# A change to a kernel

A Trainium2 kernel in raw Bass. Each change is traced through the code before it is run; then its result is given, and at the end why.

## The inputs

From the reference program:

~~~python
kernel_name = 'mk_decoder_preln_d2_seqx_r8_6fa470'
~~~

The reference program's inputs, by name, type and shape:

~~~text
x: float32 [16, 64, 128]
ctx_768: float32 [16, 64, 96]
mask_BxS2_bk0: bool [16, 64]
L0_attn_qkv_kernel: float32 [128, 384]
L0_attn_qkv_bias: float32 [1, 384]
L0_xattn_Wq: float32 [128, 128]
L0_xattn_bq: float32 [128]
L0_xattn_Wk: float32 [96, 128]
L0_xattn_bk: float32 [128]
L0_xattn_Wv: float32 [96, 128]
L0_xattn_bv: float32 [128]
L0_ffn_gate_w: float32 [8, 128]
L0_ffn_w1: float32 [8, 128, 128]
L0_ffn_b1: float32 [8, 128]
L0_ffn_w2: float32 [8, 128, 128]
L0_ffn_b2: float32 [8, 128]
L0_ffn_w3: float32 [8, 128, 128]
L0_ffn_b3: float32 [8, 128]
L0_ffn_sw1: float32 [128, 128]
L0_ffn_sb1: float32 [128]
L0_ffn_sw2: float32 [128, 128]
L0_ffn_sb2: float32 [128]
L0_ffn_sw3: float32 [128, 128]
L0_ffn_sb3: float32 [128]
L1_attn_A: float32 [32, 32]
L1_attn_B: float32 [32, 128]
L1_attn_C: float32 [128, 32]
L1_attn_gamma: float32 [128]
L1_attn_beta: float32 [128]
L1_xattn_W_q: float32 [128, 512]
L1_xattn_W_k: float32 [96, 512]
L1_xattn_W_v: float32 [96, 512]
L1_xattn_W_o: float32 [512, 128]
L1_xattn_b_o: float32 [128]
L1_ffn_Wg: float32 [128, 8]
L1_ffn_W1: float32 [8, 128, 256]
L1_ffn_W2: float32 [8, 256, 128]
~~~

## The kernel

This version passes the check below. Parts that the changes do not touch are left out, as marked.

~~~python
import concourse.bass as bass
from concourse import mybir
from contextlib import ExitStack
def decoder_kernel(nc: bass.Bass, w, out):
    fp32 = mybir.dt.float32
    bf16 = mybir.dt.bfloat16
    int32 = mybir.dt.int32
    uint8 = mybir.dt.uint8
    ALU = mybir.AluOpType
    ACT = mybir.ActivationFunctionType
    AX = mybir.AxisListType
    B, S, D = w["x"].shape
    DC = w["ctx_768"].shape[2]
    P = 128
    NT = B * S // P
    N = B * S
    HALF = N // 2
    EPS = 1e-5
# ... lines 19 to 26 stand in the diff
    XATTN1_SCALE = DH1 ** -0.5
    NHP = H1 // 2
    E0 = 8
# ... lines 30 to 32 left out
    NS = 32
# ... lines 34 to 40 left out
    HT = NT // 2
    HB = B // 2
    ctx = ExitStack()
    with ctx:
        def sb(name, shape, dt=fp32):
            return ctx.enter_context(nc.sbuf_tensor(name, shape, dt))
        def sem(name):
            return ctx.enter_context(nc.semaphore(name))
        def per_row(ap, n):
            return ap.unsqueeze(2).broadcast_to([ap.shape[0], ap.shape[1], n])
        def per_col(ap, n):
            return ap.unsqueeze(1).broadcast_to([ap.shape[0], n, ap.shape[1]])
        bank = [ctx.enter_context(nc.psum_tensor(f"bank{i}", [P, 512], fp32)) for i in range(8)]
        X = sb("X", [P, NT, D])
        XN = sb("XN", [P, NT, D])
        XT = sb("XT", [P, N])
# ... lines 57 to 63 left out
        ident = sb("ident", [P, P])
        perm = sb("perm", [P, P], bf16)
        causal = sb("causal", [P, NPAIR, S], bf16)
        onesb = sb("onesb", [P, P], bf16)
        trib = sb("trib", [P, P], bf16)
# ... lines 69 to 75 stand in the diff
        Wv0 = sb("Wv0", [DC, D])
        bv0 = sb("bv0", [P, D])
# ... lines 78 to 98 left out
        KH = Wb[:, 0:N].rearrange("p (c n t) -> p n c t", c=CH, t=GT)
        VH = Wb[:, N:2 * N].rearrange("p (c n t) -> p n c t", c=CH, t=GT)
        QA = Wb[:, 2 * N:4 * N].rearrange("p (n g a) -> p n g a", g=2, a=S)
        masku = sb("masku", [P, N], uint8)
        maskf = sb("maskf", [P, N])
        maskrow = sb("maskrow", [1, N], bf16)
# ... lines 105 to 130 stand in the diff
        E0s = QKVT[:, 1, :]
# ... lines 132 to 150 left out
        add = sb("add", [P, E1], int32)
# ... lines 152 to 157 left out
        qkv_d = [nc.dram_tensor(f"{name}_scratch", [P, N], fp32).ap() for name in ("q", "k", "v")]
        o_d = nc.dram_tensor("o_scratch", [2, P, HALF], fp32).ap()
        def pair_of(name):
            return [sem(f"{name}_a"), sem(f"{name}_b")]
        ld_x = pair_of("ld_x")
        ld_ctx = sem("ld_ctx")
        ld_vecs = sem("ld_vecs")
# ... lines 165 to 174 left out
        c_fill = sem("c_fill")
# ... lines 176 to 181 stand in the diff
        l_root = pair_of("l_root")
        xt_psum = pair_of("xt_psum")
        xt_ready = pair_of("xt_ready")
        prep_psum = sem("prep_psum")
        prep_act = sem("prep_act")
        v0_psum = sem("v0_psum")
        v0_ready = sem("v0_ready")
        mask_ready = sem("mask_ready")
        kv_psum = sem("kv_psum")
        kv_ready = sem("kv_ready")
        kv_dve = sem("kv_dve")
        pow_psum = sem("pow_psum")
        pow_ready = sem("pow_ready")
        p_psum = pair_of("p_psum")
        k_copied = sem("k_copied")
        q_copied = sem("q_copied")
        v_copied = sem("v_copied")
# ... lines 199 to 203 left out
        ld_vh = sem("ld_vh")
# ... lines 205 to 221 stand in the diff
        o_dve = pair_of("o_dve")
# ... lines 223 to 229 stand in the diff
        b_sub = pair_of("b_sub")
# ... lines 231 to 233 left out
        b_trc = pair_of("b_trc")
        b_pv = pair_of("b_pv")
        b_added = pair_of("b_added")
# ... lines 237 to 281 left out
        def half(h):
            return slice(h * HALF, (h + 1) * HALF)
        def tiles(h):
            return slice(h * HT, (h + 1) * HT)
# ... lines 286 to 290 left out
        POWER_OF = {1: (A2, ((A1T, A1), (A1, A1T))), 2: (A4, ((A2T, A2), (A1, A2T), (A2, A2T))),
                    3: (A8, ((A4T, A4), (A4, A4T))), 4: (A16, ((A8T, A8), (A4, A8T), (A8, A8T))),
# ... lines 293 to 299 stand in the diff
            return tile[:, HB:B, :].rearrange("p n (c t) -> p n c t", t=GT)
        SEARCH = BITS // STEP
        @block.sync
        def _(sp):
# ... lines 304 to 315 left out
            sp.dma_start(Wk0[:, :], w["L0_xattn_Wk"]).then_inc(ld_x0, 16)
            sp.dma_start(Wv0[:, :], w["L0_xattn_Wv"]).then_inc(ld_x0, 16)
            sp.dma_start(Wq0[:, :], w["L0_xattn_Wq"]).then_inc(ld_x0, 16)
# ... lines 319 to 331 stand in the diff
            store(2, v_copied, st_v)
# ... lines 333 to 346 left out
            for h in range(2):
                sp.wait_ge(o_act[h], 1)
                sp.wait_ge(o_dve[h], 1)
                sp.dma_start(o_d[h, :, :].rearrange("(c e) (b s) -> e b c s", e=HD, s=S)
                             .rearrange("e b c s -> (e b) c s"), OT2).then_inc(st_o[h], 16)
# ... lines 352 to 359 stand in the diff
                                     ).then_inc(ld_f1, 16)
            for k, (b, t0, n) in enumerate(LAST[:-1]):
                sp.wait_ge(m_done, k + 1)
# ... lines 363 to 365 left out
        def _(pool):
# ... lines 367 to 386 left out
            nc.gpsimd.memset(trib[:, :], 1.0).then_inc(c_fill, 1)
# ... lines 388 to 430 stand in the diff
                    pool.wait_ge(b_added[h], 1)
# ... lines 432 to 537 left out
            weigh_probs(6)
# ... lines 539 to 545 stand in the diff
            def fill(n):
# ... lines 547 to 557 left out
            def keys_values1(j):
                h, i = j // 8, (j % 8) // 2
                if j == 0:
                    pe.wait_ge(ld_x0, 80)
                    pe.wait_ge(mask_ready, 2)
                    pe.wait_ge(pow_ready, 1)
                    pe.wait_ge(q_copied, 1)
# ... lines 565 to 571 stand in the diff
                    pe.wait_ge(f_h, 2 * (E0 + 1))
                if j >= 12:
                    pe.wait_ge(kv_ready, j - 5)
# ... lines 575 to 580 left out
            pe.wait_ge(c_warm, 1)
# ... lines 582 to 588 stand in the diff
            pe.wait_ge(c_wp, 1)
            pe.wait_ge(prep_act, 1)
# ... lines 591 to 612 left out
            def values0(h):
                pe.wait_ge(q_copied, 2)
                pe.wait_ge(v_copied, 2)
                for t in range(HT):
                    last = mm(bank[6 + h][:, t * P:(t + 1) * P], CTXT[:, (HT * h + t) * P:(HT * h + t + 1) * P],
# ... lines 618 to 711 stand in the diff
                pe.wait_ge(b_trc[h], 1)
                pe.wait_ge(v0_ready, 2)
# ... lines 714 to 720 stand in the diff
                pe.wait_ge(xt_ready[h], 3)
# ... lines 722 to 919 left out
            keys_values1(2)
# ... lines 921 to 984 stand in the diff
            weigh_values(15)
# ... lines 986 to 1141 left out
        def _(act):
# ... lines 1143 to 1147 left out
            for q in range(BQ):
                act.dma_start(Apow[q * NS:(q + 1) * NS, 0, q * NS:(q + 1) * NS], w["L1_attn_A"]
                              ).then_inc(ld_ssm, 16)
# ... lines 1151 to 1160 stand in the diff
            def by_head(bank_i):
                return bank[bank_i][:, :].rearrange("p (n h t) -> p n h t", h=CH, t=GT)
# ... lines 1163 to 1175 stand in the diff
            def ssm_operands():
                act.wait_ge(prep_psum, 4)
                act.wait_ge(c_fill, 4)
                AF(BT[:, :], bank[2][:, 0:NS], ACT.Copy)
                for q in range(BQ):
                    rows = slice(q * NS, (q + 1) * NS)
# ... lines 1182 to 1186 left out
            def keys_values1(j):
                h, i = j // 8, (j % 8) // 2
                act.wait_ge(kv_psum, j + 1)
                dst = K1T[:, i, half(h)] if j % 2 == 0 else V1[:, HT * h + i, :]
                AF(dst, bank[kv_bank(j)][:, :], ACT.Copy).then_inc(kv_ready, 1)
            def widen_keys(a):
                act.wait_ge(c_heads, 1)
                act.wait_ge(ld_kh, 16)
                AF(early(KB[:, a, :, :]), KH[:, 0:HB, :, :], ACT.Copy, scale=pairs[:, a:a + 1]).then_inc(kb_early, 1)
# ... lines 1196 to 1214 stand in the diff
                AF(Apow[:, first:first + n, :], bank[7][:, 0:n * P].rearrange("p (a n) -> p a n", a=n), ACT.Copy
                   ).then_inc(pow_ready, 1)
            def exponentials(n):
                act.wait_ge(a_sub, n + 1)
                AF(Es[:, n % 3, :], Es[:, n % 3, :], ACT.Exp, scale=ATTN_SCALE).then_inc(a_exp, 1)
            def copy_probs(n):
# ... lines 1221 to 1227 stand in the diff
                    act.wait_ge(st_o[0], 16)
                for part in range(2 if h == 1 else 1):
                    act.wait_ge(o_psum[h], part + 1)
# ... lines 1231 to 1249 stand in the diff
            def gate_copy(h):
                act.wait_ge(g_combt[h], 1)
                AF(combT[:, half(h)], bank[7][0:E0 + 1, :], ACT.Copy).then_inc(g_combc[h], 1)
# ... lines 1253 to 1308 left out
# ... lines 1309 to 1365 stand in the diff
# ... lines 1366 to 1485 left out
        def _(dve):
            V = nc.vector
            steps = [0]
            def then(ins):
                steps[0] += 1
                ins.then_inc(v_step, 1)
                dve.wait_ge(v_step, steps[0])
# ... lines 1493 to 1505 left out
            def ln_apply(n, h):
                dve.wait_ge(l_root[h], n + 1 if n < 4 else n + 2)
                if n >= 1:
                    dve.wait_ge(xt_ready[h], n)
                for t in range(h * HT, (h + 1) * HT):
                    V.tensor_scalar(XN[:, t, :], X[:, t, :], mv[:, t, 0:1], rs[:, 0, t:t + 1], ALU.subtract, ALU.mult
                                    ).then_inc(xn_ready[h], 1)
# ... lines 1513 to 1530 left out
# ... lines 1531 to 1545 stand in the diff
                dve.wait_ge(mask_ready, 1)
                dve.wait_ge(prep_act, 3)
                V.tensor_tensor(CTXTM, CTXT[:, :], CTXTM, ALU.mult).then_inc(mask_ready, 1)
# ... lines 1549 to 1560 left out
            def widen_keys(a):
                dve.wait_ge(c_heads, 1)
                dve.wait_ge(ld_kh, 16)
                V.tensor_scalar(early(KB[:, a, :, :]), KH[:, 0:HB, :, :], pairs[:, a:a + 1], None, ALU.mult
                                ).then_inc(kb_early, 1)
            def widen_queries():
                dve.wait_ge(ld_qh, 16)
                V.tensor_scalar(early(QA[:, :, 0, :]), QH[:, 0:HB, :, :], evens[:, 0:1], None, ALU.mult).then_inc(qa_early, 1)
            def value_blocks(g):
                dve.wait_ge(v2_psum, g + 1)
# ... lines 1571 to 1601 stand in the diff
                for g2 in range(2):
                    last = V.tensor_copy(
                        OT2[:, :, S // 2:S].rearrange("p c (q g t) -> p q g c t", q=4, g=2)[:, :, g2, :, :],
                        bank[7][0:S, :].rearrange("p (q g c t) -> p q g c t", q=4, g=2, c=CH)[:, :, g2, :, :])
# ... lines 1606 to 1616 stand in the diff
            def cross0_prob(h):
# ... lines 1618 to 1620 left out
                then(V.reciprocal(sm[:, NT + h, 2, 0:4], sm[:, NT + h, 1, 0:4]))
# ... lines 1622 to 1628 stand in the diff
# ... lines 1629 to 1767 left out
            def add_last():
                e = E1 - 1
                for k, (b, t0, n) in enumerate(LAST):
                    dve.wait_ge(m_down, 2 * e + k + 1)
                    for t in range(t0, t0 + n):
                        last = V.scalar_tensor_tensor(X[:, t, :], bank[b][:, (t - t0) * P:(t - t0 + 1) * P],
                                                      rt[:, 9, t, e:e + 1], X[:, t, :], ALU.mult, ALU.add)
# ... lines 1775 to 1826 stand in the diff
# ... lines 1827 to 1944 left out
~~~

## The check

Each version is built for the chip and then run in the instruction-level simulator with its race detector on. The run must end, and the outputs must be finite and agree with the reference within bounds. A version can fail by a data race, a semaphore race, a deadlock, NaN or inf, wrong values, a read of memory that it has not written, or a refusal by the build. The simulator fills memory that was never written with NaN and refuses most reads of bytes that still belong to an earlier tile. The race detector takes semaphore waits and drains, with what follows from them, as order. Queue order serves between TensorE's matmuls and transposes, except in the row-tile case below; on another engine it does not order a compute instruction's write after an earlier compute instruction's read, whatever the distance. It also counts as data races, when nothing orders them, two engines on one PSUM bank and 32-partition quadrant, reads included; two matmuls from different row tiles of one tiling mode into one bank and quadrant; and two Pool instructions in which different Q7 cores both read or both write the same 16 partitions, the cores being counted from each operand's start partition. A wait on an engine's compute instruction covers its earlier compute instructions. Most reads of SBUF or PSUM bytes last written under another tensor's name are refused, padding included.

## Change 1, to the kernel above

~~~diff
--- before.py
+++ after.py
@@ -19,8 +19,10 @@
     CH, HD = 16, 8
     GT = S // CH
     NPAIR = S // (2 * GT)
-    VW = 2 * HD + 1
-    VN = 2 * VW
+    VW = HD + 1
+    NP4 = 4
+    NM = B // 2
+    NU = B
     ATTN_SCALE = 1.0 / (2.0 * D) ** 0.5
     XATTN0_SCALE = 1.0 / float(D) ** 0.5
     H1, DH1 = 8, 64
@@ -69,7 +71,7 @@
         em8 = sb("em8", [P, NT, E0])
         jconst = sb("jconst", [P, NC, E1], int32)
         vecs = sb("vecs", [31, P])
-        cols = sb("cols", [P, 31])
+        cols = sb("cols", [P, 34])
         Wp = sb("Wp", [P, 3, D])
         Wq0 = sb("Wq0", [P, D])
         Wk0 = sb("Wk0", [DC, D])
@@ -105,26 +107,27 @@
         CTXTM = maskf[0:DC, :]
         QKVT = sb("QKVT", [P, 3, N])
         big = sb("big", [P, 16 * N])
-        KB = big[:, 8 * N:].rearrange("p (a n k) -> p a n k", a=NPAIR, k=S)
+        KB = big[:, 8 * N:12 * N].rearrange("p (a n k) -> p a n k", a=NP4, k=S)
         K1T = big[:, 0:4 * N].rearrange("p (a n) -> p a n", n=N)
         V1 = big[:, 4 * N:8 * N].rearrange("p (t n) -> p t n", t=NT)
         ys = big[:, 8 * N:].rearrange("p (e t d) -> p e t d", e=E1, d=D)
+        VD = big[:, 13 * N:14 * N].rearrange("p (n c t) -> p n c t", c=CH, t=GT)
+        biases = big[0:3, 14 * N:14 * N + P]
         V2 = sb("V2", [P, CH, S])
         QH = V2[:, :, :].rearrange("p c s -> p (c s)").rearrange("p (c n t) -> p n c t", c=CH, t=GT)
-        VB = B * NPAIR * VW
+        VB = NM * CH * 2 * VW
         VP = VB
-        att = sb("att", [P, VP + 2 * N])
-        Vb = att[:, 0:VB].rearrange("p (b q r v) -> p b q r v", b=B, r=2, v=VW)
+        att = sb("att", [P, 4 * N])
+        Vb = att[:, 0:VB].rearrange("p (m h n v) -> p m h n v", m=NM, n=2, v=VW)
         Opos = att[:, VP:VP + N].rearrange("p (h a e b) -> p h a e b", h=2, a=NPAIR, e=HD)
-        VD = att[:, VP:VP + 2 * N].rearrange("p (n r a) -> p n r a", r=2, a=S)
-        OT2 = att[0:S, VP + N:VP + 2 * N].rearrange("p (c s) -> p c s", s=S)
+        OT2 = big[0:S, 12 * N:13 * N].rearrange("p (c s) -> p c s", s=S)
         OT = sb("OT", [P, N])
-        pairs = sb("pairs", [P, NPAIR])
+        pairs = sb("pairs", [P, NP4])
         evens = sb("evens", [P, 2])
-        mx0 = sb("mx0", [P, B, NPAIR])
+        mx0 = sb("mx0", [P, NU, NPAIR])
         Es = sb("Es", [P, 3, 512])
         PTs = sb("PTs", [P, 2, 512])
-        rO = sb("rO", [P, B, NPAIR])
+        rO = sb("rO", [P, NU, NPAIR])
         K0T = sb("K0T", [P, N])
         V0 = sb("V0", [P, NT, D])
         Q0T = QKVT[:, 0, :]
@@ -176,6 +179,9 @@
         c_heads = sem("c_heads")
         c_wp = sem("c_wp")
         c_misc = sem("c_misc")
+        c_bias = sem("c_bias")
+        vd_early = sem("vd_early")
+        vd_late = sem("vd_late")
         v_step = sem("v_step")
         xn_ready = pair_of("xn_ready")
         l_var = pair_of("l_var")
@@ -205,17 +211,17 @@
         kb_early = sem("kb_early")
         kb_late = sem("kb_late")
         qa_early = sem("qa_early")
-        vd_pool = sem("vd_pool")
-        vd_act = sem("vd_act")
         v2_psum = sem("v2_psum")
         vb_act = sem("vb_act")
         vb_dve = sem("vb_dve")
         a_scores = sem("a_scores")
+        a_max = sem("a_max")
         a_sub = sem("a_sub")
         a_exp = sem("a_exp")
         a_tr = sem("a_tr")
         a_trc = sem("a_trc")
         a_pv = sem("a_pv")
+        a_inv = sem("a_inv")
         a_norm = sem("a_norm")
         o_psum = pair_of("o_psum")
         o_act = pair_of("o_act")
@@ -223,7 +229,6 @@
         st_o = pair_of("st_o")
         ld_o = pair_of("ld_o")
         x_psum = pair_of("x_psum")
-        x_added = pair_of("x_added")
         b_q = pair_of("b_q")
         b_qc = pair_of("b_qc")
         b_scores = pair_of("b_scores")
@@ -293,7 +298,7 @@
                     5: (A32T, ((A16, A16T),)), 6: (A48T, ((A16, A32T),))}
         SHIFTS = (((1, A1T), (2, A2T), (3, A3T)), ((4, A4T), (8, A8T), (12, A12T)), ((16, A16T), (32, A32T), (48, A48T)))
         def kv_bank(j):
-            return 2 + j % 4 if j < 4 else 1 + j % 2 if j < 8 else j % 4
+            return 2 + j % 4 if j < 4 else j % 2 if j < 8 else j % 4
         def early(tile):
             return tile[:, 0:HB, :].rearrange("p n (c t) -> p n c t", t=GT)
         def late(tile):
@@ -319,13 +324,13 @@
             sp.dma_start(Wk1[:, :], w["L1_xattn_W_k"]).then_inc(ld_x0, 16)
             sp.dma_start(Wv1[:, :], w["L1_xattn_W_v"]).then_inc(ld_x0, 16)
             def by_head(s):
-                return qkv_d[s].rearrange("(c e) (h x) -> e h c x", e=HD, x=S).rearrange("e h c x -> (e h) c x")
+                return qkv_d[s].rearrange("(h e) (c x) -> e c h x", e=HD, x=S).rearrange("e c h x -> (e c) h x")
             def store(s, copied, stored):
                 sp.wait_ge(copied, 2)
-                sp.dma_start(qkv_d[s], QKVT[:, s, :]).then_inc(stored, 16)
+                sp.dma_start(by_head(s), QKVT[:, s, :].rearrange("p (h x) -> p h x", x=S)).then_inc(stored, 16)
             def load(s, stored, dst, loaded):
                 sp.wait_ge(stored, 16)
-                sp.dma_start(dst.rearrange("p (c x) -> p c x", x=S), by_head(s)).then_inc(loaded, 16)
+                sp.dma_start(dst, qkv_d[s]).then_inc(loaded, 16)
             store(1, k_copied, st_k)
             store(0, q_copied, st_q)
             load(1, st_k, Wb[:, 0:N], ld_kh)
@@ -352,8 +357,8 @@
                 sp.wait_ge(st_o[h], 16)
                 sp.dma_start(OT[:, half(h)], o_d[h, :, :]).then_inc(ld_o[h], 16)
                 if h == 0:
-                    sp.wait_ge(a_scores, B)
-                    sp.wait_ge(v2_psum, 4)
+                    sp.wait_ge(a_scores, NU)
+                    sp.wait_ge(v2_psum, 2)
                     sp.dma_start(W1b, w["L1_ffn_W1"].rearrange("e d f -> d e f")).then_inc(ld_f1, 16)
                     for e in range(E1):
                         sp.dma_start(W2b[:, e, :, :], w["L1_ffn_W2"][e, :, :].rearrange("(k p) d -> p k d", p=P)
@@ -388,43 +393,43 @@
             nc.gpsimd.iota(jconst[:, :, :], pattern=[[1, NC], [0, E1]], base=1, channel_multiplier=0).then_inc(c_misc, 1)
             nc.gpsimd.memset(onesb[:, :], 1.0).then_inc(c_misc, 1)
             pool.wait_ge(c_ident, 1)
-            nc.gpsimd.tensor_copy(perm[:, :].rearrange("k (g c t) -> k g c t", g=2, c=CH),
-                                  ident[:, :].rearrange("k (g t c) -> k g c t", g=2, c=CH)).then_inc(c_misc, 1)
+            for u2 in range(2):
+                rows = slice(u2 * S, (u2 + 1) * S)
+                for g2 in range(2):
+                    pool.wait_ge(c_misc, 2 + 2 * u2 + g2)
+                    nc.gpsimd.tensor_copy(perm[rows, g2 * S:(g2 + 1) * S].rearrange("k (c t) -> k c t", c=CH),
+                                          ident[rows, rows].rearrange("k (t c) -> k c t", c=CH)).then_inc(c_misc, 1)
             for e in range(E0):
                 nc.gpsimd.memset(em8[:, :, e], float(e - E0)).then_inc(c_misc, 1)
             nc.gpsimd.memset(comb[:, :, E0], 1.0).then_inc(c_misc, 1)
             pool.wait_ge(c_fill, 4)
             for g2 in range(2):
-                pool.wait_ge(c_misc, 4 + E0 + g2)
+                pool.wait_ge(c_misc, 7 + E0 + g2)
                 part = causal[g2 * S:(g2 + 1) * S, :, :].rearrange("p a (c t) -> p a c t", t=GT)
                 nc.gpsimd.affine_select(out=part, in_=part, compare_op=ALU.is_ge, fill=-1.0e38, base=0,
                                         pattern=[[0, NPAIR], [-1, CH], [-CH, GT]], channel_multiplier=1).then_inc(c_misc, 1)
-            pool.wait_ge(c_misc, 4 + E0 + 2)
+            pool.wait_ge(c_misc, 7 + E0 + 2)
             nc.gpsimd.affine_select(out=trib[:, :], in_=trib[:, :], compare_op=ALU.is_gt, fill=0.0, base=0,
                                     pattern=[[1, P]], channel_multiplier=-1).then_inc(c_misc, 1)
             for p2 in range(2):
-                pool.wait_ge(c_misc, 4 + E0 + 3 + p2)
-                nc.gpsimd.memset(Vb[p2 * S:(p2 + 1) * S, :, :, p2, 2 * HD], 1.0).then_inc(c_misc, 1)
-            pool.wait_ge(c_misc, 4 + E0 + 2 + 1 + 2)
+                pool.wait_ge(c_misc, 7 + E0 + 3 + p2)
+                nc.gpsimd.memset(Vb[p2 * S:(p2 + 1) * S, :, :, p2, HD], 1.0).then_inc(c_misc, 1)
+            pool.wait_ge(c_misc, 7 + E0 + 2 + 1 + 2)
             pool.wait_ge(c_heads, 1)
             pool.wait_ge(ld_kh, 16)
-            nc.gpsimd.tensor_scalar(early(KB[:, NPAIR - 1, :, :]), KH[:, 0:HB, :, :],
-                                    pairs[:, NPAIR - 1:NPAIR], None, ALU.mult).then_inc(kb_early, 1)
-            pool.wait_ge(kb_early, NPAIR)
             def widen_keys(a):
                 nc.gpsimd.tensor_scalar(late(KB[:, a, :, :]), KH[:, HB:B, :, :], pairs[:, a:a + 1], None, ALU.mult
                                         ).then_inc(kb_late, 1)
                 pool.wait_ge(kb_late, a + 1)
-            pool.wait_ge(ld_vh, 16)
-            nc.gpsimd.tensor_copy(VD[:, :, 0, :].rearrange("p n (c t) -> p n c t", t=GT), VH).then_inc(vd_pool, 1)
-            pool.wait_ge(vd_pool, 1)
-            for a in range(NPAIR):
+            for a in range(NP4):
                 widen_keys(a)
             pool.wait_ge(ld_qh, 16)
             for g2 in range(2):
                 nc.gpsimd.tensor_scalar(late(QA[:, :, g2, :]), QH[:, HB:B, :, :], evens[:, g2:g2 + 1], None, ALU.mult
                                         ).then_inc(kb_late, 1)
-                pool.wait_ge(kb_late, NPAIR + 1 + g2)
+                pool.wait_ge(kb_late, NP4 + 1 + g2)
+            pool.wait_ge(ld_vh, 16)
+            nc.gpsimd.tensor_copy(VD[:, HB:B, :, :], VH[:, HB:B, :, :]).then_inc(vd_late, 1)
             def add_part(h, e, t):
                 i = (E0 + 1) * h + e
                 if e == 0 and t == 0:
@@ -539,7 +544,7 @@
             weigh_probs(7)
             root(6, 0)
             root(6, 1)
-        C_MISC = 4 + E0 + 2 + 1 + 2
+        C_MISC = 7 + E0 + 2 + 1 + 2
         @block.tensor
         def _(pe):
             mm = nc.tensor.matmul
@@ -565,7 +570,7 @@
                     pe.wait_ge(v_copied, 1)
                     pe.wait_ge(k_copied, 2)
                 if j == 4:
-                    pe.wait_ge(a_sub, 15)
+                    pe.wait_ge(a_sub, 14)
                 if 6 <= j < 8:
                     pe.wait_ge(kv_ready, j - 3)
                 if j == 8:
@@ -582,7 +587,10 @@
             fill(16)
             pe.wait_ge(c_ident, 1)
             pe.wait_ge(ld_vecs, 128)
-            nc.tensor.transpose(bank[4][:, 0:31], vecs[:, :], ident[0:31, 0:31]).then_inc(prep_psum, 1)
+            pe.wait_ge(c_bias, 1)
+            nc.tensor.transpose(bank[4][:, 0:31], vecs[:, :], ident[0:31, 0:31])
+            nc.tensor.transpose(bank[4][:, 31:34], biases[:, :], ident[0:3, 0:3]
+                                ).then_inc(prep_psum, 1)
             transpose_xn(0, 0, 0)
             fill(3)
             transpose_xn(0, 1, 1)
@@ -618,94 +626,106 @@
                               Wv0[:, :], start=True, stop=True)
                 last.then_inc(v0_psum, 1)
             def transpose_values(g):
-                if g == 0:
-                    pe.wait_ge(vd_pool, 1)
-                    pe.wait_ge(vd_act, 1)
-                if g == 2:
-                    pe.wait_ge(v0_ready, 2)
+                pe.wait_ge(v0_ready, 2)
+                pe.wait_ge((vd_early, vd_late)[g], 1)
                 for i in range(4):
-                    last = nc.tensor.transpose(bank[4 + g][:, i * P:(i + 1) * P],
-                                               VD[:, 4 * g + i, :, :].rearrange("p r a -> p (r a)"), ident[:, :])
+                    n = 2 * (4 * g + i)
+                    last = nc.tensor.transpose(bank[6 + g][:, i * P:(i + 1) * P], VD[:, n:n + 2, :, :].rearrange("p n c t -> p (n c t)"), ident[:, :])
                 last.then_inc(v2_psum, 1)
-            def scores(n):
-                if n == 0:
+            def scores(m):
+                if m == 0:
                     pe.wait_ge(c_misc, C_MISC)
                     pe.wait_ge(prep_act, 5)
-                    pe.wait_ge(pow_ready, 1)
-                if n == 2:
+                if m == 1:
                     pe.wait_ge(kv_ready, 2)
                     pe.wait_ge(kv_dve, 2)
-                if n == HB:
-                    pe.wait_ge(kb_late, NPAIR + 2)
-                if n >= 3:
-                    pe.wait_ge(a_sub, n - 2)
-                dst = bank[n % 3]
-                mm(dst[:, :], perm[:, :], causal[:, :, :].rearrange("p a k -> p (a k)"), start=True, stop=False)
-                if n == 0:
-                    pe.wait_ge(kb_early, NPAIR)
+                if m == NM // 2:
+                    pe.wait_ge(kb_late, NP4 + 2)
+                if m >= 2:
+                    pe.wait_ge(a_sub, 2 * m - 2)
+                for u2 in range(2):
+                    rows = slice(u2 * S, (u2 + 1) * S)
+                    mm(bank[2 * (m % 2) + u2][:, :], perm[rows, :], causal[rows, :, :].rearrange("p a k -> p (a k)"),
+                       start=True, stop=False, skip_group_check=True)
+                if m == 0:
+                    pe.wait_ge(kb_early, NP4)
                     pe.wait_ge(qa_early, 2)
-                mm(dst[:, :], QA[:, n, :, :].rearrange("p g a -> p (g a)"), KB[:, :, n, :], start=False, stop=True).then_inc(a_scores, 1)
-            def transpose_probs(n):
-                pe.wait_ge(a_exp, n + 1)
-                if n >= 1:
-                    pe.wait_ge(a_trc, n)
-                for p4 in range(4):
-                    last = nc.tensor.transpose(bank[3][:, p4 * P:(p4 + 1) * P],
-                                               Es[:, n % 3, p4 * P:(p4 + 1) * P], ident[:, :])
+                for n2 in range(2):
+                    for u2 in range(2):
+                        rows, n = slice(u2 * S, (u2 + 1) * S), 2 * m + n2
+                        dst = bank[2 * (m % 2) + u2][:, :].rearrange("p (a n k) -> p a n k", n=2, k=S)
+                        last = mm(dst[:, :, n2, :], QA[rows, n, :, :].rearrange("p g a -> p (g a)"), KB[rows, :, n, :],
+                                  start=False, stop=True, skip_group_check=True)
+                        if n2 == 1:
+                            last.then_inc(a_scores, 1)
+            def transpose_probs(u):
+                pe.wait_ge(a_exp, u + 1)
+                if u >= 1:
+                    pe.wait_ge(a_trc, u)
+                else:
+                    pe.wait_ge(kv_ready, 2)
+                for p4 in range(NP4):
+                    last = nc.tensor.transpose(bank[4][:, p4 * P:(p4 + 1) * P],
+                                               Es[:, u % 3, p4 * P:(p4 + 1) * P], ident[:, :])
                 last.then_inc(a_tr, 1)
-            def weigh_values(n):
-                pe.wait_ge(a_trc, n + 1)
-                if n == 0:
-                    pe.wait_ge(vb_act, 4)
-                    pe.wait_ge(vb_dve, 4)
-                if n >= 2:
-                    pe.wait_ge(a_norm, n - 1)
-                for p4 in range(4):
-                    first = (4 * n + p4) * 2 * VW
-                    last = mm(bank[4 + n % 2][:, p4 * VN:(p4 + 1) * VN],
-                              PTs[:, n % 2, p4 * P:(p4 + 1) * P], att[:, first:first + VN], start=True, stop=True)
+            def weigh_values(u):
+                pe.wait_ge(a_trc, u + 1)
+                if u == 0:
+                    pe.wait_ge(vb_act, 2)
+                if u == HB:
+                    pe.wait_ge(vb_dve, 2)
+                if u >= 2:
+                    pe.wait_ge(a_norm, u - 1)
+                if u == 9:
+                    pe.wait_ge(o_act[0], 1)
+                for p4 in range(NP4):
+                    for g2 in range(2):
+                        head = (u % 2) * 2 * NP4 + 2 * p4 + g2
+                        last = mm(bank[5 + u % 2][g2 * S:(g2 + 1) * S, p4 * 2 * VW:(p4 + 1) * 2 * VW],
+                                  PTs[:, u % 2, p4 * P + g2 * S:p4 * P + (g2 + 1) * S],
+                                  Vb[:, u // 2, head, :, :].rearrange("p n v -> p (n v)"), start=True, stop=True)
                 last.then_inc(a_pv, 1)
             def outputs_by_feature(h):
                 pe.wait_ge(a_norm, HB * (h + 1))
                 if h == 0:
                     pe.wait_ge(pow_ready, 1 + len(POWER_OF))
                 for pair in range(NPAIR):
-                    last = nc.tensor.transpose(bank[((6, 7), (0, 3))[h][pair // 4]][0:S, (pair % 4) * P:(pair % 4 + 1) * P],
+                    last = nc.tensor.transpose(bank[((6, 7), (2, 3))[h][pair // 4]][0:S, (pair % 4) * P:(pair % 4 + 1) * P],
                                                Opos[:, h, pair, :, :].rearrange("p e b -> p (e b)"), ident[:, :])
                     if pair % 4 == 3:
                         last.then_inc(o_psum[h], 1)
             def power(r):
                 pe.wait_ge(pow_ready, r)
                 if r == 1:
-                    pe.wait_ge(vb_dve, 4)
+                    pe.wait_ge(vb_dve, 2)
                 for k, (a, b) in enumerate(POWER_OF[r][1]):
                     last = mm(bank[7][:, k * P:(k + 1) * P], Apow[:, a, :], Apow[:, b, :], start=True, stop=True)
                 last.then_inc(pow_psum, 1)
             def outputs_by_token(h):
                 pe.wait_ge(ld_o[h], 16)
                 if h == 0:
-                    pe.wait_ge(o_act[0], 1)
+                    pe.wait_ge(o_dve[0], 1)
                 else:
-                    pe.wait_ge(b_added[0], 1)
+                    pe.wait_ge(a_norm, NU)
                 for t in range(HT):
-                    last = nc.tensor.transpose(bank[6][:, t * P:(t + 1) * P],
+                    last = nc.tensor.transpose(bank[7 - h][:, t * P:(t + 1) * P],
                                                OT[:, (h * HT + t) * P:(h * HT + t + 1) * P], ident[:, :])
                 last.then_inc(x_psum[h], 1)
             def cross0_q(h):
                 pe.wait_ge(xt_ready[h], 2)
-                mm(bank[6][:, :], Wq0[:, :], XT[:, half(h)], start=True, stop=True).then_inc(b_q[h], 1)
+                mm(bank[7 - h][:, :], Wq0[:, :], XT[:, half(h)], start=True, stop=True).then_inc(b_q[h], 1)
             def cross0_scores(h):
                 pe.wait_ge(b_qc[h], 1)
                 pe.wait_ge(prep_act, 5)
                 for i in range(HB):
                     u, o, r, b = i // 4, (i // 2) % 2, i % 2, h * HB + i
-                    last = mm(bank[6][o * S:(o + 1) * S, (2 * u + r) * S:(2 * u + r + 1) * S],
+                    last = mm(bank[7 - h][o * S:(o + 1) * S, (2 * u + r) * S:(2 * u + r + 1) * S],
                               Q0T[:, b * S:(b + 1) * S], K0T[:, b * S:(b + 1) * S], start=True, stop=True)
                 last.then_inc(b_scores[h], 1)
             def cross0_transpose(h):
                 pe.wait_ge(b_prob[h], 1)
                 for u in range(2):
-                    last = nc.tensor.transpose(bank[6][:, u * P:(u + 1) * P],
+                    last = nc.tensor.transpose(bank[7 - h][:, u * P:(u + 1) * P],
                                                E0s[:, h * HALF + u * P:h * HALF + (u + 1) * P], ident[:, :])
                 last.then_inc(b_tr[h], 1)
             def cross0_values(h):
@@ -714,7 +734,7 @@
                 for i in range(HB):
                     u, o, r, t = i // 4, (i // 2) % 2, i % 2, i // 2
                     first = h * HALF + 2 * P + u * P + o * S
-                    last = mm(bank[6][r * S:(r + 1) * S, t * P:(t + 1) * P], E0s[r * S:(r + 1) * S, first:first + S],
+                    last = mm(bank[7 - h][r * S:(r + 1) * S, t * P:(t + 1) * P], E0s[r * S:(r + 1) * S, first:first + S],
                               V0[r * S:(r + 1) * S, h * HT + t, :], start=True, stop=True)
                 last.then_inc(b_pv[h], 1)
             def gate(h):
@@ -921,64 +941,54 @@
             keys_values1(3)
             scores(0)
             scores(1)
+            transpose_values(0)
+            transpose_probs(0)
+            transpose_probs(1)
             scores(2)
+            weigh_values(0)
+            transpose_probs(2)
+            weigh_values(1)
+            transpose_values(1)
+            transpose_probs(3)
             scores(3)
-            transpose_values(0)
-            transpose_values(1)
-            transpose_values(2)
-            transpose_probs(0)
-            scores(4)
-            transpose_probs(1)
-            transpose_values(3)
-            scores(5)
-            scores(6)
-            transpose_probs(2)
-            weigh_values(0)
-            power(1)
-            weigh_values(1)
-            transpose_probs(3)
             weigh_values(2)
             transpose_probs(4)
+            weigh_values(3)
+            power(1)
             power(2)
-            scores(7)
-            weigh_values(3)
-            power(3)
             transpose_probs(5)
+            scores(4)
             weigh_values(4)
             transpose_probs(6)
+            weigh_values(5)
+            power(3)
+            transpose_probs(7)
             power(4)
-            scores(8)
-            weigh_values(5)
-            scores(9)
+            scores(5)
+            weigh_values(6)
+            transpose_probs(8)
             power(5)
-            transpose_probs(7)
-            weigh_values(6)
             weigh_values(7)
             power(6)
-            transpose_probs(8)
+            transpose_probs(9)
+            scores(6)
+            weigh_values(8)
             outputs_by_feature(0)
-            scores(10)
-            scores(11)
-            scores(12)
-            transpose_probs(9)
-            scores(13)
             transpose_probs(10)
-            weigh_values(8)
+            transpose_probs(11)
+            scores(7)
             weigh_values(9)
-            transpose_probs(11)
+            weigh_values(10)
+            transpose_probs(12)
             outputs_by_token(0)
-            scores(14)
-            scores(15)
-            weigh_values(10)
             weigh_values(11)
-            transpose_probs(12)
+            transpose_probs(13)
             transpose_xn(1, 0, 7)
-            transpose_probs(13)
             cross0_q(0)
             weigh_values(12)
             cross0_scores(0)
+            transpose_probs(14)
             weigh_values(13)
-            transpose_probs(14)
             transpose_probs(15)
             weigh_values(14)
             cross0_transpose(0)
@@ -1151,10 +1161,13 @@
                 act.dma_start(Cn[:, q, :], w["L1_attn_C"]).then_inc(ld_ssm, 16)
             act.dma_start(Bn[:, :], w["L1_attn_B"]).then_inc(ld_ssm, 16)
             act.wait_ge(ld_qkv, 16)
-            AF(Wp[:, :, :].rearrange("d s (c e) -> d c s e", e=HD),
+            AF(Wp[:, :, :].rearrange("d s (e c) -> d c s e", e=HD),
                Wqkv[:, :].rearrange("d (c s e) -> d c s e", s=3, e=HD), ACT.Copy).then_inc(c_wp, 1)
+            act.wait_ge(ld_vecs, 128)
+            AF(biases[:, :].rearrange("s (e c) -> s e c", c=CH), vecs[0:3, :].rearrange("s (c e) -> s e c", e=HD), ACT.Copy
+               ).then_inc(c_bias, 1)
             act.wait_ge(prep_psum, 1)
-            AF(cols[:, :], bank[4][:, 0:31], ACT.Copy).then_inc(prep_act, 1)
+            AF(cols[:, :], bank[4][:, 0:34], ACT.Copy).then_inc(prep_act, 1)
             copy_xt(0, 0, 0)
             copy_xt(0, 1, 1)
             act.wait_ge(prep_act, 1)
@@ -1163,13 +1176,13 @@
             def head_rows(s, h):
                 return QKVT[:, s, :].rearrange("p (h n t) -> p n h t", h=CH, t=GT)[:, h * HB:(h + 1) * HB, :, :]
             act.wait_ge(p_psum[0], 1)
-            AF(head_rows(1, 0), by_head(2), ACT.Identity, bias=cols[:, 1:2]).then_inc(k_copied, 1)
+            AF(head_rows(1, 0), by_head(2), ACT.Identity, bias=cols[:, 32:33]).then_inc(k_copied, 1)
             act.wait_ge(p_psum[1], 1)
-            AF(head_rows(1, 1), by_head(5), ACT.Identity, bias=cols[:, 1:2]).then_inc(k_copied, 1)
+            AF(head_rows(1, 1), by_head(5), ACT.Identity, bias=cols[:, 32:33]).then_inc(k_copied, 1)
             act.wait_ge(p_psum[0], 3)
-            AF(head_rows(2, 0), by_head(4), ACT.Identity, bias=cols[:, 2:3]).then_inc(v_copied, 1)
+            AF(head_rows(2, 0), by_head(4), ACT.Identity, bias=cols[:, 33:34]).then_inc(v_copied, 1)
             act.wait_ge(p_psum[1], 3)
-            AF(head_rows(2, 1), by_head(7), ACT.Identity, bias=cols[:, 2:3]).then_inc(v_copied, 1)
+            AF(head_rows(2, 1), by_head(7), ACT.Identity, bias=cols[:, 33:34]).then_inc(v_copied, 1)
             def context(h):
                 act.wait_ge(prep_psum, 2 + h)
                 AF(CTXT[:, half(h)], bank[h][0:DC, :], ACT.Copy).then_inc(prep_act, 1)
@@ -1196,19 +1209,16 @@
             def widen_queries():
                 act.wait_ge(ld_qh, 16)
                 AF(early(QA[:, :, 1, :]), QH[:, 0:HB, :, :], ACT.Copy, scale=evens[:, 1:2]).then_inc(qa_early, 1)
-            def widen_values():
+            def align_values():
                 act.wait_ge(ld_vh, 16)
-                AF(VD[:, :, 1, :].rearrange("p n (c t) -> p n c t", t=GT), VH, ACT.Copy).then_inc(vd_act, 1)
+                AF(VD[:, 0:HB, :, :], VH[:, 0:HB, :, :], ACT.Copy).then_inc(vd_early, 1)
             def value_blocks(g):
                 act.wait_ge(v2_psum, g + 1)
                 act.wait_ge(c_misc, C_MISC)
                 for r in range(2):
                     rows = slice(r * S, (r + 1) * S)
-                    for g2 in range(2):
-                        last = AF(Vb[rows, 4 * g:4 * g + 4, :, r, g2 * HD:(g2 + 1) * HD],
-                                  bank[4 + g][rows, :].rearrange("p (n e q r g) -> p n q r g e", n=4, e=HD, r=2, g=2
-                                                                 )[:, :, :, r, g2, :], ACT.Copy)
-                    last.then_inc(vb_act, 1)
+                    AF(Vb[rows, 4 * g:4 * g + 4, :, r, 0:HD],
+                       bank[6 + g][rows, :].rearrange("p (m h e) -> p m h e", m=4, e=HD), ACT.Copy).then_inc(vb_act, 1)
             def power(r):
                 act.wait_ge(pow_psum, r)
                 first, n = POWER_OF[r][0], len(POWER_OF[r][1])
@@ -1221,7 +1231,7 @@
                 act.wait_ge(a_tr, n + 1)
                 if n >= 2:
                     act.wait_ge(a_pv, n - 1)
-                AF(PTs[:, n % 2, :], bank[3][:, :], ACT.Copy).then_inc(a_trc, 1)
+                AF(PTs[:, n % 2, :], bank[4][:, :], ACT.Copy).then_inc(a_trc, 1)
             def outputs_by_feature(h):
                 act.wait_ge(o_psum[h], 1)
                 if h == 1:
@@ -1231,19 +1241,19 @@
                     for g2 in range(2):
                         last = AF(OT2[:, :, part * (S // 2):(part + 1) * (S // 2)].rearrange(
                             "p c (q g t) -> p q g c t", q=4, g=2)[:, :, g2, :, :],
-                            bank[((6, 7), (0, 3))[h][part]][0:S, :].rearrange(
+                            bank[((6, 7), (2, 3))[h][part]][0:S, :].rearrange(
                                 "p (q g c t) -> p q g c t", q=4, g=2, c=CH)[:, :, g2, :, :], ACT.Copy)
                     last.then_inc((o_act, o_dve)[part][h], 1)
             def cross0_q(h):
                 act.wait_ge(b_q[h], 1)
-                AF(Q0T[:, half(h)], bank[6][:, :], ACT.Identity, bias=cols[:, 3:4]).then_inc(b_qc[h], 1)
+                AF(Q0T[:, half(h)], bank[7 - h][:, :], ACT.Identity, bias=cols[:, 3:4]).then_inc(b_qc[h], 1)
             def cross0_exp(h):
                 act.wait_ge(b_sub[h], 1)
                 e = E0s[:, h * HALF:h * HALF + 2 * P]
                 AF(e, e, ACT.Exp, scale=XATTN0_SCALE).then_inc(b_exp[h], 1)
             def cross0_copy(h):
                 act.wait_ge(b_tr[h], 1)
-                AF(E0s[:, h * HALF + 2 * P:(h + 1) * HALF], bank[6][:, 0:2 * P], ACT.Copy).then_inc(b_trc[h], 1)
+                AF(E0s[:, h * HALF + 2 * P:(h + 1) * HALF], bank[7 - h][:, 0:2 * P], ACT.Copy).then_inc(b_trc[h], 1)
             def gate_exp(h):
                 act.wait_ge(g_sub[h], 1)
                 AF(rt[:, 1, tiles(h), :], rt[:, 1, tiles(h), :], ACT.Exp).then_inc(g_exp[h], 1)
@@ -1309,57 +1319,55 @@
             context(1)
             ssm_operands()
             keys0(0)
-            widen_keys(4)
-            widen_keys(5)
-            widen_keys(6)
+            widen_keys(0)
+            widen_keys(1)
             keys0(1)
             widen_queries()
-            widen_values()
             keys_values1(0)
             keys_values1(2)
+            align_values()
             exponentials(0)
             exponentials(1)
+            value_blocks(0)
+            copy_probs(0)
             exponentials(2)
-            copy_probs(0)
-            value_blocks(0)
-            value_blocks(2)
             copy_probs(1)
             exponentials(3)
+            copy_probs(2)
             exponentials(4)
-            copy_probs(2)
-            power(1)
+            copy_probs(3)
             exponentials(5)
-            copy_probs(3)
             copy_probs(4)
             exponentials(6)
+            power(1)
             power(2)
+            copy_probs(5)
+            exponentials(7)
+            copy_probs(6)
+            exponentials(8)
             power(3)
-            copy_probs(5)
-            copy_probs(6)
+            copy_probs(7)
             power(4)
-            exponentials(7)
-            exponentials(8)
+            exponentials(9)
+            copy_probs(8)
             power(5)
-            copy_probs(7)
+            exponentials(10)
             power(6)
-            exponentials(9)
-            outputs_by_feature(0)
-            copy_probs(8)
-            exponentials(10)
             copy_probs(9)
             exponentials(11)
+            outputs_by_feature(0)
+            copy_probs(10)
             exponentials(12)
-            copy_probs(10)
+            copy_probs(11)
             exponentials(13)
-            copy_probs(11)
             copy_probs(12)
+            exponentials(14)
+            copy_probs(13)
             copy_xt(1, 0, 7)
             cross0_q(0)
-            copy_probs(13)
-            exponentials(14)
             exponentials(15)
+            copy_probs(14)
             cross0_exp(0)
-            copy_probs(14)
             copy_probs(15)
             cross0_copy(0)
             outputs_by_feature(1)
@@ -1531,15 +1539,15 @@
             for h in range(2):
                 ln_apply(0, h)
             dve.wait_ge(c_ident, 1)
-            heads = ident[:, :].rearrange("p (e a g) -> p e a g", e=HD, g=2)
-            then(V.tensor_reduce(pairs[:, :], heads.rearrange("p e a g -> p a e g"), AX.XY, ALU.add))
-            V.tensor_reduce(evens[:, :], heads.rearrange("p e a g -> p g e a"), AX.XY, ALU.add).then_inc(c_heads, 1)
+            then(V.tensor_reduce(pairs[:, :], ident[:, :].rearrange("p (u a x) -> p a u x", u=2, a=NP4), AX.XY, ALU.add))
+            V.tensor_reduce(evens[:, :], ident[:, :].rearrange("p (y g e) -> p g y e", g=2, e=HD), AX.XY, ALU.add
+                            ).then_inc(c_heads, 1)
             for h in range(2):
                 dve.wait_ge(prep_act, 1)
                 dve.wait_ge(p_psum[h], 2)
                 V.tensor_scalar(QKVT[:, 0, :].rearrange("p (h n t) -> p n h t", h=CH, t=GT)[:, h * HB:(h + 1) * HB, :, :],
                                 bank[3 + 3 * h][:, :].rearrange("p (n h t) -> p n h t", h=CH, t=GT),
-                                cols[:, 0:1], None, ALU.add).then_inc(q_copied, 1)
+                                cols[:, 31:32], None, ALU.add).then_inc(q_copied, 1)
             def mask_context():
                 dve.wait_ge(ld_bv, 32)
                 V.tensor_copy(maskf[:, :], masku[:, :]).then_inc(mask_ready, 1)
@@ -1571,31 +1579,32 @@
                 dve.wait_ge(c_misc, C_MISC)
                 for r in range(2):
                     rows = slice(r * S, (r + 1) * S)
-                    for g2 in range(2):
-                        last = V.tensor_copy(Vb[rows, 4 * g:4 * g + 4, :, r, g2 * HD:(g2 + 1) * HD],
-                                             bank[4 + g][rows, :].rearrange("p (n e q r g) -> p n q r g e", n=4, e=HD, r=2,
-                                                                            g=2)[:, :, :, r, g2, :])
-                    last.then_inc(vb_dve, 1)
-            def normalise(n):
-                dve.wait_ge(a_pv, n + 1)
-                o = bank[4 + n % 2][:, 0:4 * VN].rearrange("p (q v) -> p q v", q=4)[:, :, 0:2 * VW]
-                o = o.rearrange("p q (r v) -> p q r v", r=2)
-                then(V.reciprocal(rO[:, n, :].rearrange("p (q r) -> p q r", r=2), o[:, :, :, 2 * HD]))
-                inv = rO[:, n, :].rearrange("p (q r) -> p q r", r=2)
-                for g2 in range(2):
-                    rows = slice(g2 * S, (g2 + 1) * S)
-                    last = V.tensor_tensor(
-                        Opos[rows, n // HB, :, :, n % HB].rearrange("p (q r) e -> p q r e", r=2),
-                        o[rows, :, :, g2 * HD:(g2 + 1) * HD],
-                        inv[rows, :, :].unsqueeze(3).broadcast_to([S, 4, 2, HD]), ALU.mult)
-                last.then_inc(a_norm, 1)
-            def subtract_max(n):
-                dve.wait_ge(a_scores, n + 1)
-                s = bank[n % 3][:, :].rearrange("p (a s) -> p a s", s=S)
-                then(V.tensor_reduce(mx0[:, n, :], s, AX.X, ALU.max))
-                if n >= 3:
-                    dve.wait_ge(a_tr, n - 2)
-                V.tensor_tensor(Es[:, n % 3, :].rearrange("p (a s) -> p a s", s=S), s, per_row(mx0[:, n, :], S),
+                    V.tensor_copy(Vb[rows, 4 * g:4 * g + 4, :, r, 0:HD],
+                                  bank[6 + g][rows, :].rearrange("p (m h e) -> p m h e", m=4, e=HD)).then_inc(vb_dve, 1)
+            def weights(u):
+                return bank[5 + u % 2][:, 0:NP4 * 2 * VW].rearrange("p (a n v) -> p a n v", n=2, v=VW)
+            def inverse(u):
+                dve.wait_ge(a_pv, u + 1)
+                V.reciprocal(rO[:, u, :].rearrange("p (a n) -> p a n", n=2), weights(u)[:, :, :, HD]).then_inc(a_inv, 1)
+            def normalise(u):
+                dve.wait_ge(a_inv, u + 1)
+                m, u2 = u // 2, u % 2
+                first = 2 * (m % (NM // 2))
+                V.tensor_tensor(
+                    Opos[:, m // (NM // 2), u2 * NP4:(u2 + 1) * NP4, :, first:first + 2].rearrange("p a e n -> p a n e"),
+                    weights(u)[:, :, :, 0:HD],
+                    rO[:, u, :].rearrange("p (a n) -> p a n", n=2).unsqueeze(3).broadcast_to([P, NP4, 2, HD]), ALU.mult
+                    ).then_inc(a_norm, 1)
+            def row_max(u):
+                dve.wait_ge(a_scores, u + 1)
+                V.tensor_reduce(mx0[:, u, :], bank[u % 4][:, :].rearrange("p (a s) -> p a s", s=S), AX.X, ALU.max
+                                ).then_inc(a_max, 1)
+            def subtract_max(u):
+                dve.wait_ge(a_max, u + 1)
+                if u >= 3:
+                    dve.wait_ge(a_tr, u - 2)
+                V.tensor_tensor(Es[:, u % 3, :].rearrange("p (a s) -> p a s", s=S),
+                                bank[u % 4][:, :].rearrange("p (a s) -> p a s", s=S), per_row(mx0[:, u, :], S),
                                 ALU.subtract).then_inc(a_sub, 1)
             def outputs_by_feature(h):
                 dve.wait_ge(o_psum[h], 2)
@@ -1606,11 +1615,11 @@
                 last.then_inc(o_dve[h], 1)
             def add_attention(h):
                 dve.wait_ge(x_psum[h], 1)
-                then(V.tensor_tensor(X[:, tiles(h), :], bank[6][:, :].rearrange("p (t d) -> p t d", d=D),
+                then(V.tensor_tensor(X[:, tiles(h), :], bank[7 - h][:, :].rearrange("p (t d) -> p t d", d=D),
                                      X[:, tiles(h), :], ALU.add))
             def cross0_sub(h):
                 dve.wait_ge(b_scores[h], 1)
-                s = bank[6][:, 0:2 * P].rearrange("p (a s) -> p a s", s=S)
+                s = bank[7 - h][:, 0:2 * P].rearrange("p (a s) -> p a s", s=S)
                 e = E0s[:, h * HALF:h * HALF + 2 * P].rearrange("p (a s) -> p a s", s=S)
                 then(V.tensor_reduce(sm[:, NT + h, 0, 0:4], s, AX.X, ALU.max))
                 V.tensor_tensor(e, s, per_row(sm[:, NT + h, 0, 0:4], S), ALU.subtract).then_inc(b_sub[h], 1)
@@ -1622,7 +1631,7 @@
                 V.tensor_tensor(e, e, per_row(sm[:, NT + h, 2, 0:4], S), ALU.mult).then_inc(b_prob[h], 1)
             def cross0_add(h):
                 dve.wait_ge(b_pv[h], 1)
-                V.tensor_tensor(X[:, tiles(h), :], bank[6][:, :].rearrange("p (t d) -> p t d", d=D),
+                V.tensor_tensor(X[:, tiles(h), :], bank[7 - h][:, :].rearrange("p (t d) -> p t d", d=D),
                                 X[:, tiles(h), :], ALU.add).then_inc(b_added[h], 1)
                 dve.wait_ge(b_added[h], 1)
             def gate_sub(h):
@@ -1775,52 +1784,81 @@
                     last.then_inc(m_done, 1)
             mask_context()
             cross0_v()
-            widen_keys(0)
-            widen_keys(1)
             widen_keys(2)
             widen_keys(3)
             widen_queries()
             values1(1)
             values1(3)
+            row_max(0)
+            row_max(1)
             subtract_max(0)
             subtract_max(1)
+            row_max(2)
+            row_max(3)
             subtract_max(2)
             subtract_max(3)
+            row_max(4)
+            inverse(0)
+            subtract_max(4)
+            normalise(0)
+            row_max(5)
+            inverse(1)
+            subtract_max(5)
+            normalise(1)
             value_blocks(1)
-            value_blocks(3)
-            subtract_max(4)
-            subtract_max(5)
-            normalise(0)
+            row_max(6)
+            inverse(2)
             subtract_max(6)
-            normalise(1)
             normalise(2)
+            row_max(7)
+            inverse(3)
+            subtract_max(7)
             normalise(3)
+            row_max(8)
+            inverse(4)
+            subtract_max(8)
+            normalise(4)
             mask_row()
-            normalise(4)
-            subtract_max(7)
-            subtract_max(8)
+            row_max(9)
+            inverse(5)
+            subtract_max(9)
             normalise(5)
-            subtract_max(9)
+            row_max(10)
+            inverse(6)
+            subtract_max(10)
             normalise(6)
+            row_max(11)
+            inverse(7)
+            subtract_max(11)
             normalise(7)
+            row_max(12)
+            inverse(8)
+            subtract_max(12)
+            normalise(8)
             outputs_by_feature(0)
-            subtract_max(10)
-            subtract_max(11)
-            subtract_max(12)
+            row_max(13)
+            inverse(9)
             subtract_max(13)
-            normalise(8)
             normalise(9)
+            row_max(14)
+            inverse(10)
+            subtract_max(14)
+            normalise(10)
             add_attention(0)
             ln_moments(1, 0)
-            subtract_max(14)
-            ln_apply(1, 0)
-            normalise(10)
+            row_max(15)
+            inverse(11)
             subtract_max(15)
             normalise(11)
+            ln_apply(1, 0)
+            inverse(12)
+            inverse(13)
             normalise(12)
+            normalise(13)
             cross0_sub(0)
             cross0_prob(0)
-            normalise(13)
+            inverse(14)
+            inverse(15)
             normalise(14)
             normalise(15)
             cross0_add(0)
~~~

### Trace

1. Hunks in order.
- Constants: `VW = 9`, `NP4 = 4`, `NM`, `NU`. From `CH = 16`, `rows = slice(r*S, ...)` over 128 partitions, `HB` and `weigh_values(15)`: S = 64, B = 16, N = 1024, GT = 4, NPAIR = 8, NM = 8, NU = 16.
- `cols` grows to 34 columns.
- `KB` = `big[8N:12N]`, `OT2` = `big[0:S, 12N:13N]`, `VD` = `big[13N:14N]`, `biases` = `big[0:3, 14N:14N+P]`; `att` is 4N; `Vb`, `pairs` change shape.
- Semaphores: new `c_bias`, `vd_early`, `vd_late`, `a_max`, `a_inv`; `vd_pool`, `vd_act`, `x_added` go.
- `kv_bank` for j = 4..7 becomes banks 0, 1.
- The head permutation moves from load to store; the `W1b` waits change.
- Pool: `perm` in four copies, `c_misc` +3, key widening, late `VD` copy.
- PE: `a_sub` 14, bias transpose, two-row-tile scores in banks 0..3, probabilities in bank 4, values in banks 5/6, cross-attention in `bank[7 - h]`, new order.
- ACT and DVE: bias copy, new banks, `row_max` and `inverse` split off, new orders.

2. Space and counts. `att` was 16·8·17 + 2048 = 4224 columns and is now 4096; it shrinks. VB = 8·16·2·9 = 2304, and `Opos` ends at 3328, inside 4096. `c_misc`: iota 1, onesb 2, perm 3..6, em8 7..14, comb 15 = 7 + E0, causal 17, trib 18, ones 20 = `C_MISC`. The perm copies wait for 2, 3, 4, 5, each the previous count. `kb_early` gets two from ACT and two from DVE, 4 = NP4. `kb_late` reaches 4 + 2.

3. Row tiles in `scores`. Rows 0..63 write `bank[2*(m%2)]`, rows 64..127 write the next bank. The Trainium skill, "PSUM — Partial Sum Buffer", says different row tiles must not write one bank at once; here each has its own bank. The mask matmul has `start=True` over all 512 columns, and the two strided `start=False` matmuls add onto set bits in disjoint columns. Reuse: `scores(m)` waits `a_sub >= 2m-2`; m = 2 waits 2 (units 0, 1, banks 0, 1), m = 7 waits 12 (units 10, 11, banks 2, 3).

4. `Vb` writers. Pool sets `Vb[p2 half, :, :, p2, HD]`; `value_blocks` writes `Vb[r half, m, :, r, 0:HD]`. The matmul reads `Vb[:, u//2, head, :, :]` on all 128 partitions, so the off-diagonal blocks need a zero fill. The old layout needed the same; the fill would be in Pool lines 367 to 386, which are left out.

5. Bank 6, now shared by odd `weigh_values`, `transpose_values(0)`, `outputs_by_feature(0)` and h = 1 cross-attention.
- `weigh_values(1)` after ACT `value_blocks(0)`: `weigh_values(0)` waited `vb_act >= 2`.
- `outputs_by_feature(0)` waits `a_norm >= 8`, so `normalise(7)` has read bank 6.
- `weigh_values(9)` waits `o_act[0]`, the ACT read of bank 6.
- `outputs_by_token(1)` waits `a_norm >= NU`, covering `normalise(15)`.
All four close.

6. Bank 7. `transpose_values(1)` follows `v0_ready >= 2`; `pow_ready >= 1` was taken in `keys_values1(0)`. `power(1)` waits `vb_dve >= 2`. `outputs_by_feature(0)` waits `pow_ready >= 7`. `outputs_by_token(0)` waits `o_dve[0]`. `transpose_xn(1, 0, 7)` writes bank 7 after `add_attention(0)` has read it: DVE runs `add_attention(0)` through `then`, and `ln_apply(1, 0)` later raises `xn_ready`. The body of `transpose_xn` is left out. `cross0_q(0)` waits `xt_ready[0] >= 2`, the copy out of bank 7.

7. Banks 4 and 5. `kv_bank` gives 2, 3, 4, 5 for j = 0..3. ACT copies j = 0, 2 (`kv_ready` 2), DVE j = 1, 3 (`kv_dve` 2). `scores(1)` waits for both before banks 2, 3 are written, and precedes `transpose_probs(0)` and `weigh_values(0)`. `transpose_probs(u)` waits `a_trc >= u`. `weigh_values(u)` waits `a_norm >= u-1`. `inverse(12)`, `inverse(13)` read banks 5, 6; `weigh_values(14)` waits `a_norm >= 13`, `normalise(12)`.

8. `PTs`: is a slot overwritten before it is consumed? PE issues `transpose_probs(11)` before `weigh_values(9)`; `copy_probs(11)` waits `a_pv >= 10`, which `weigh_values(9)` supplies. That needs `a_trc >= 10`, `a_norm >= 8` and `o_act[0]`, all earlier in ACT and DVE order than `copy_probs(11)`.

9. Deadlock walk. PE `transpose_probs(1)` needs `a_exp` 2 and `a_trc` 1; ACT runs exp 0, exp 1, `value_blocks(0)` (`transpose_values(0)` is already issued), `copy_probs(0)`. `subtract_max(3)` needs `a_tr` 1. `row_max(4)` needs `scores(2)`, issued before `weigh_values(0)`. `transpose_values(1)` follows `weigh_values(1)` and feeds DVE `value_blocks(1)`. `scores(3)` needs `a_sub` 4. `power(1)` needs DVE past `subtract_max(5)` (`a_tr` 3) and `normalise(1)`. `power(2)` needs ACT `power(1)`, behind exp 6, which needs `subtract_max(6)`: `a_tr` 4, `inverse(2)`, `scores(3)`, all issued. `power(5)` needs ACT `power(4)`, behind `copy_probs(7)` (`a_pv` 6). `power(6)` needs `copy_probs(8)`, `a_pv >= 7`: `weigh_values(6)` is issued. `outputs_by_feature(0)` needs `a_norm` 8, behind `subtract_max(11)` (`a_tr` 9, met), and ACT `power(6)`, behind exp 10. `transpose_probs(11)` needs exp 11, before ACT `outputs_by_feature(0)`. `transpose_xn(1,0,7)` needs `ln_apply(1,0)`, behind `subtract_max(15)` (`a_tr` 13) and `normalise(11)`; both producers are issued earlier. No cycle appears.

10. Late bank reuse. `keys_values1(4)` waits `a_sub >= 14`; units 12, 13 are the last readers of banks 0, 1. `outputs_by_feature(1)` into banks 2, 3 waits `a_norm >= 16`, after `subtract_max(15)`.

11. Moved regions of `big`. `biases` is written by ACT after `ld_vecs >= 128` and read after `c_bias`. `VD` halves are read after `vd_early` and `vd_late`. `OT2` no longer overlaps `VD`. `ys` covers these bytes later, long behind the attention chain; its writers are left out.

12. Pool neighbours. The `VD` copy follows `pool.wait_ge(kb_late, NP4 + 2)`. The later Pool work `add_part` has no wait on `vd_late` itself. The printed `pool.wait_ge(b_added[h], 1)` follows DVE `value_blocks(1)`, which follows `transpose_values(1)` and so `vd_late`; the chain orders it. The perm copies are chained one by one; operands start at partition 0 or 64 alike. `W1b` waits `a_scores >= 16` (readers of `QA`) and `v2_psum >= 2` (both `VH` readers).

13. `Es` and same-engine reads. `subtract_max(u)` waits `a_tr >= u-2`, which follows exp of unit u-3. `mx0` and `rO` reads wait `a_max`, `a_inv`.

14. Layout. `Wp` is written as `(e c)` with `e=HD`, and `biases` uses the same `(e c)` order. `by_head` sends SBUF partition (e c) to DRAM partition (h e). After the load p = 64u + 16a + 8g + e, matching `pairs` `(u a x)` and `evens` `(y g e)`; head = 8u + 2a + g matches `weigh_values`. `Opos` pair index 4u + a with partition half g is consistent with `OT2`.

15. Forecast. No printed line yields a race, cycle or wrong index. The riskiest new access is `weigh_values(9)` writing bank 6 after the feature transposes, closed by `pe.wait_ge(o_act[0], 1)`. Residual risk lies in the left-out `Vb` fill, `transpose_xn` and the strided store. A pass is expected.

Verdict before the run: it passes the check (chance of passing: 62 in 100).

### Result

The version failed with a data race.

~~~text
RaceCondition: Serialization hazard (Pool instruction with Q7 core 0 writing SBUF partitions 64-79 then Pool instruction with Q7 core 4 writing SBUF partitions 64-79): the earlier instruction is Pool instruction #23 and engine Pool is only synchronized with Pool instructions through #22 when the current instruction issues; two Q7 cores both reading, or both writing, the same 16 SBUF partitions at the same time can corrupt data and hang the Pool engine (seen on trn2 hardware). Make the Pool engine wait for the earlier instruction's completion before it issues the current one.
Earlier instruction:
I-157 :  PL TensorCopy wait:S[c_misc]>=5 out=[dt.bfloat16@perm_set+8256:[[128, 64], [1, 64]]] in=[dt.float32@ident_set+8256:[[128, 64], [1, 16], [16, 4]]]  update:S[c_misc]++1
Current instruction:
I-158 :  PL Memset out=[dt.float32@em8_set:[[64, 128], [8, 8]]] mode=Const constant=3238002688  update:S[c_misc]++1
~~~

## Trying a fix

The earlier instruction, Pool #23 (I-157), is the last `perm` copy, `u2 = 1, g2 = 1`: it waits `c_misc >= 5` and raises the count to 6. Its operands start at partition 64, so core 0 writes partitions 64-79. The current instruction, I-158, is the first `em8` memset. It starts at partition 0, so core 4 writes 64-79, and it carries no wait; Pool is synchronized only through #22. The change set this off by splitting one copy starting at partition 0 into four, waiting only before each copy. Pool must wait for the last copy too. `pool.wait_ge(c_misc, 6)` before the `em8` loop does this once for every later instruction; reordering the copies would leave the neighbour relation open. The `causal`, `trib` and `Vb` halves are already chained, and the wait for 20 closes the last.

~~~diff
--- before.py
+++ after.py
@@ -400,4 +400,5 @@
                     nc.gpsimd.tensor_copy(perm[rows, g2 * S:(g2 + 1) * S].rearrange("k (c t) -> k c t", c=CH),
                                           ident[rows, rows].rearrange("k (t c) -> k c t", c=CH)).then_inc(c_misc, 1)
+            pool.wait_ge(c_misc, 6)
             for e in range(E0):
                 nc.gpsimd.memset(em8[:, :, e], float(e - E0)).then_inc(c_misc, 1)
~~~

The iota, `onesb` and four `perm` copies raise `c_misc` to exactly 6, so the wait needs no later increment and cannot deadlock. It covers #23 before any `em8` memset issues. No count or space changes, and `C_MISC` stays 20. The main risk is a second fault hidden by this early stop, in the left-out `Vb` fill, the new bank sharing or the reordered engine streams. The printed chains appear closed, so a pass is more likely than not. Chance of passing: 77 in 100.

The patched version passed the check.

The pass confirms that `pool.wait_ge(c_misc, 6)` closes the reported pair and that no other fault fails this check; the patched version was not run on a chip. The patch cures the fault, giving up only overlap between the last `perm` copy and the memset. "reordering the copies would leave the neighbour relation open" is false: with `u2 = 1` first, the last copy starts at partition 0.

## Why change 1 failed

The rule that decides the case comes from the check description and the message: cores count from each operand's start partition, and two different cores must not both read, or both write, the same 16 partitions unordered. The message shows that this holds even across tensors: `perm` and `em8`.

The passing kernel's single copy of `perm[:, :]` started at partition 0 like the memset, so each core kept its partitions.

The message reports corruption and hangs on trn2. The Trainium skill, "GPSIMD Engine Reference", agrees that consecutive Pool instructions are no barrier between cores.

The trace in hindsight. Step 12 went wrong: "The perm copies are chained one by one; operands start at partition 0 or 64 alike." It took the chain to be closed at its end and never compared the last copy with the instruction after it.

Step 2 already held the numbers: waits "2, 3, 4, 5" and "perm 3..6". No printed wait on `c_misc` asked for 6 in the failing version, and the next one on Pool, `7 + E0 + g2`, stands after the `em8` and `comb` memsets. Setting `rows` = 64..127 beside the full-height `em8[:, :, e]`, under the check's stated rule on start partitions, would have shown the clash.

Step 15's "No printed line yields a race" is therefore false. The counts in step 2 hold on a recount, and the patched version, which waits for the 6 found there, passed.

To carry over. When a full-height Pool instruction is split into partition halves, compare start partitions with every earlier or later Pool instruction that no wait orders with it, whatever tensors they touch. A loop that waits only before each instruction leaves the last one unordered against what follows, until some later wait covers it; that is a hazard where different cores both read or both write the same partitions.
